# A change to a kernel

A Trainium2 kernel in raw Bass. Each change is traced through the code before it is run; then its result is given, and at the end why.

## The inputs

From the reference program:

~~~python
kernel_name = 'mk_adaln_attn_ffn_d4_seqx_r8_a2a9c1'
~~~

The reference program's inputs, by name, type and shape:

~~~text
x: float32 [4, 256, 256]
fside_BxSxS_0: float32 [4, 256, 256]
cond_512: float32 [4, 64]
L0_cond_w: float32 [256]
L0_cond_u: float32 [256]
L0_attn_w_qkv: float32 [256, 768]
L0_attn_b_qkv: float32 [768]
L0_attn_w_out: float32 [256, 256]
L0_attn_b_out: float32 [256]
L0_cond2_w: float32 [256]
L0_cond2_u: float32 [256]
L0_ffn_gate_w: float32 [16, 256]
L0_ffn_w13: float32 [16, 352, 256]
L0_ffn_w2: float32 [16, 256, 176]
L0_ffn_sw13: float32 [704, 256]
L0_ffn_sw2: float32 [256, 352]
L1_cond_w: float32 [256]
L1_cond_u: float32 [256]
L1_attn_key: float32 [2, 256, 256]
L1_attn_value: float32 [2, 256, 256]
L1_attn_Wqkv: float32 [768, 256]
L1_attn_Wproj: float32 [256, 256]
L1_attn_bproj: float32 [256]
L1_cond2_w: float32 [256]
L1_cond2_u: float32 [256]
L1_ffn_router_w: float32 [8, 256]
L1_ffn_gate_w: float32 [8, 176, 256]
L1_ffn_up_w: float32 [8, 176, 256]
L1_ffn_down_w: float32 [8, 256, 176]
L2_cond_w: float32 [256]
L2_cond_u: float32 [256]
L2_attn_A: float32 [256, 64]
L2_attn_B: float32 [256, 64]
L2_attn_C_w: float32 [256, 256]
L2_attn_C_b: float32 [256]
L2_attn_D_w: float32 [256, 256]
L2_attn_D_b: float32 [256]
L2_attn_log_delta: float32 [256]
L2_cond2_w: float32 [256]
L2_cond2_u: float32 [256]
L2_ffn_w_gate: float32 [1024, 256]
L2_ffn_w_up: float32 [1024, 256]
L2_ffn_w_down: float32 [256, 1024]
L2_ffn_ln_weight: float32 [1024]
L3_cond_w: float32 [256]
L3_cond_u: float32 [256]
L3_attn_Wq: float32 [256, 512]
L3_attn_Wk: float32 [256, 256]
L3_attn_Wv: float32 [256, 256]
L3_attn_Wo: float32 [512, 256]
L3_cond2_w: float32 [256]
L3_cond2_u: float32 [256]
L3_ffn_Wg: float32 [8, 256, 256]
L3_ffn_Wu: float32 [8, 256, 256]
L3_ffn_Wd: float32 [8, 256, 256]
L3_ffn_Ga: float32 [2, 256, 64]
L3_ffn_Gb: float32 [2, 64, 256]
L3_ffn_Ua: float32 [2, 256, 64]
L3_ffn_Ub: float32 [2, 64, 256]
L3_ffn_Da: float32 [2, 256, 64]
L3_ffn_Db: float32 [2, 64, 256]
L3_ffn_Wr: float32 [256, 8]
L3_ffn_temperature: float32 [1]
~~~

## The kernel

This version passes the check below. Parts that the changes do not touch are left out, as marked.

~~~python
from contextlib import ExitStack
import numpy as np
import concourse.bass as bass
from concourse import mybir
F32 = mybir.dt.float32
F32R = mybir.dt.float32r
BF16 = mybir.dt.bfloat16
ALU = mybir.AluOpType
ACT = mybir.ActivationFunctionType
AX = mybir.AxisListType
P = 128
B, T, C = 4, 256, 256
N = B * T
KC = C // P
HALF = N // 2
HEADS, SLOT = 16, 32
GROUPS = HEADS * SLOT // P
CONDS = 8
EXPERT_ROWS = 16
GRANULES = P // EXPERT_ROWS
E30 = float(np.exp(np.float32(30.0)))
MAGIC = float(1.5 * 2 ** 23)
NEG = -1.0e30
CAP = 50.0
L2I = 1024
TILES = N // P
ATTN_COLS = 2 * GROUPS * P + C
G_SLOT = (0, 3, 1, 0, 2, 3, 1, 2)
UNITS = ([(0, 0)] + [u for b in range(B) for u in ((0, b + 1), (1, b)) if u != (0, B)]
# ... lines 30 to 36 stand in the diff
    with ctx:
        def sb(name, shape, dt=F32):
            return ctx.enter_context(nc.sbuf_tensor(name, shape, dt))
        def sem(name):
            return ctx.enter_context(nc.semaphore(name))
        banks = ctx.enter_context(nc.psum_tensor("bank", [P, 8, 512], F32))
        bank = [banks[:, i, :] for i in range(8)]
        x = sb("x", [P, KC, N])
        work = sb("work", [P, 4, N])
        h = work[:, 0:2, :]
        h_hi = sb("h_hi", [P, KC, N], F32R)
        h_lo = sb("h_lo", [P, KC, N], F32R)
        G = sb("G", [P, 4, KC, N])
        side = sb("side", [P, KC, N])
        ek = sb("ek", [P, KC, N])
        ekv = sb("ekv", [P, KC, N])
        wu = sb("wu", [P, 2, KC, CONDS])
        cond_bc = work[:, 3, 0:B * 64].rearrange("p (b d) -> p b d", b=B)
        tf4 = sb("tf4", [P, 4, B])
        ew = sb("ew", [P, 2, KC * CONDS])
        decay = sb("decay", [P, KC, CONDS * B])
        keep = sb("keep", [P, KC, CONDS * B])
        gscale = sb("gscale", [P, 2, B])
        wkv_y = sb("wkv_y", [P, 2, KC, T])
        wkv_e = sb("wkv_e", [P, KC, T])
        wkv_num = sb("wkv_num", [P, KC, T])
        ident = sb("ident", [P, P])
# ... lines 64 to 69 stand in the diff
        turn_bias = sb("turn_bias", [P, 2, GROUPS])
        w_attn = sb("w_attn", [P, KC, ATTN_COLS])
        w_out = sb("w_out", [P, 4, C])
        bias_attn = sb("bias_attn", [P, 8 + KC + KC])
        bias_v = sb("bias_v", [P, C])
        hb = sb("hb", [P, KC, T])
        sum_rows = sb("sum_rows", [P, GROUPS, P])
        sum_pick = sb("sum_pick", [P, GROUPS, P])
        slot_one = sb("slot_one", [P, 1])
        v_sb = sb("v_sb", [P, 2, HEADS * SLOT])
        prob_mem = sb("probs", [P, 8 * 512])
        probs = prob_mem[:, 0:4 * 512].rearrange("p (d k) -> p d k", d=4)
        probs_t = prob_mem[:, 4 * 512:6 * 512].rearrange("p (d k) -> p d k", d=2)
        attn_t = prob_mem[:, 6 * 512:8 * 512].rearrange("p (g t) -> p g t", t=T)
        w_raw = sb("w_raw", [P, 2, 768])
        w_gu_hi = sb("w_gu_hi", [P, 2, 512], F32R)
        w_gu_lo = sb("w_gu_lo", [P, 2, 512], F32R)
        w_d_hi = sb("w_d_hi", [P, 2, 256], F32R)
        w_d_lo = sb("w_d_lo", [P, 2, 256], F32R)
        c_rows = sb("c_rows", [P, 2, N])
        act_s = sb("act_s", [P, 2, 512])
# ... lines 91 to 93 left out
        act_lo = sb("act_lo", [P, 2, 512], F32R)
# ... lines 95 to 109 left out
        qk = c_rows[:, :, :].rearrange("p a (b t) -> p (a b) t", t=T)
        rope_a = act_s[:, 0, :].rearrange("p (g t) -> p g t", g=2)
        rope_b = act_s[:, 1, :].rearrange("p (g t) -> p g t", g=2)
        c_t = prob_mem[0:16, 2 * N:3 * N]
# ... lines 114 to 119 left out
        c_dram = {l: nc.dram_tensor(f"c_{l}", (e, N), F32).ap() for l, e in (("L0", 16), ("L1", 8), ("L3", 8))}
# ... lines 121 to 138 left out
        const_p = sem("const_p")
# ... lines 140 to 152 left out
        def den_dve(dve, o, e=None):
            n, b = UNITS[o]
            tok = slice(b * T, b * T + T)
            e = wkv_e[:, :, :] if e is None else e[:, :, tok]
            dve.wait_ge(wkv_exp, o + 1)
            dve.wait_ge(wkv_bwd, 4 * o + 4)
            dve.scalar_tensor_tensor(out=wkv_num[:, :, :], in0=e, scalar=E30, in1=side[:, :, tok],
# ... lines 160 to 260 left out
            for f in range(2):
                sp.dma_start(w_raw[:, f, :], io["L3_w"][2 * e + f]).then_inc(lora_raw[f], 16)
        def lora_out_sp(sp, e):
            sp.wait_ge(lora_add, 10 * e + 10)
            for f in range(2):
                sp.dma_start(lora_dram[2 * e + f], w_raw[:, f, :]).then_inc(lora_out, 16)
            sp.wait_ge(lora_out, 32 * e + 32)
        def setup_pool(pool):
            pool.memset(ident[:, :], 0.0).then_inc(const_p, 1)
            pool.memset(ident_bf[:, :], 0.0).then_inc(const_p, 1)
            pool.memset(negmask[:, :], 0.0).then_inc(const_p, 1)
            pool.memset(sum_cols[:, :, :], 0.0).then_inc(const_p, 1)
            pool.memset(starts[:, :], 1.0).then_inc(const_p, 1)
            pool.memset(half_c[:, :], -0.5).then_inc(const_p, 1)
            pool.memset(magic_c[:, 0:1], MAGIC).then_inc(const_p, 1)
            pool.memset(magic_c[:, 1:2], -MAGIC).then_inc(const_p, 1)
            pool.memset(floor_c[:, 0:1], -1e-8).then_inc(const_p, 1)
# ... lines 278 to 284 stand in the diff
                pool.affine_select(out=m[:, :], in_=m[:, :], compare_op=ALU.not_equal, fill=1.0, base=0,
                                   pattern=[[-1, P]], channel_multiplier=1).then_inc(const_p, 1)
            sum_pool(pool, 0)
            A0.turn_weights_pool(pool)
            for b in range(1, B):
                tok = slice(b * T, b * T + T)
                pool.wait_ge(setup_a, 5)
                pool.tensor_tensor(ekv[:, :, tok], ek[:, :, tok], side[:, :, tok], ALU.mult).then_inc(setup_p, 1)
            for at in (0, 2 * P):
                m = negmask[:, at:at + P]
                pool.affine_select(out=m, in_=m, compare_op=ALU.is_ge, fill=NEG, base=0,
                                   pattern=[[-1, P]], channel_multiplier=1).then_inc(const_p, 1)
            for g in range(GROUPS):
                pool.memset(sum_cols[:, g, g::GROUPS], 1.0).then_inc(const_p, 1)
                split = sum_rows[:, g, :].rearrange("p (j d) -> p j d", d=SLOT)
                pool.affine_select(out=split, in_=split, compare_op=ALU.not_equal, fill=1.0, base=-g,
                                   pattern=[[-SLOT, P // SLOT], [0, SLOT]], channel_multiplier=1).then_inc(const_p, 1)
                split = sum_pick[:, g, g::GROUPS].rearrange("p (j i) -> p j i", j=P // SLOT)
                pool.affine_select(out=split, in_=split, compare_op=ALU.not_equal, fill=1.0, base=-16,
                                   pattern=[[-SLOT, P // SLOT], [0, SLOT // GROUPS]], channel_multiplier=1).then_inc(const_p, 1)
        def ternary_abs_act(act, i, half):
            if half == 0:
                act.wait_ge(wq_in, 16 * i + 16)
            act.activation(wq_flat[i][:, half * N:half * N + N], wq_raw[:, half * N:half * N + N], ACT.Abs,
# ... lines 309 to 317 left out
        def ternary_round_dve(dve, i, half):
            if half == 0:
                dve.wait_ge(wq_step, 7 * i + 3)
            w = wq_raw[:, half * N:half * N + N]
            dve.tensor_scalar(w, w, wq_stat[:, i, 2:3], MAGIC, ALU.mult, ALU.add).then_inc(wq_step, 1)
        def ternary_clip_dve(dve, i, half):
            dve.wait_ge(wq_step, 7 * i + 4 + half)
            w = wq_raw[:, half * N:half * N + N]
            dve.tensor_scalar(w, w, MAGIC + 1.0, MAGIC - 1.0, ALU.min, ALU.max).then_inc(wq_step, 1)
        def ternary_act(act, i, half):
            act.wait_ge(wq_step, 7 * i + 6 + half)
            a = act.activation(wq_flat[i][:, half * N:half * N + N], wq_raw[:, half * N:half * N + N], ACT.Identity,
# ... lines 330 to 332 left out
        def setup_act(act):
# ... lines 334 to 343 left out
            act.activation(ek[:, :, T:N], ek[:, :, T:N], ACT.Exp).then_inc(setup_a, 1)
# ... lines 345 to 348 left out
            for half in range(2):
                tok = slice(half * HALF, half * HALF + HALF)
                act.activation(work[:, 2:4, tok], x[:, :, tok], ACT.Tanh, scale=0.5).then_inc(n_tanh, 1)
            act.preload_act_table_set("natural_log_exp_and_others")
            act.wait_ge(const_p, 10)
            inv_act(act, 0)
        def setup_dve(dve):
# ... lines 356 to 359 left out
            dve.tensor_scalar(ek[:, :, T:N], side[:, :, T:N], 30.0, None, ALU.min).then_inc(setup_v, 1)
# ... lines 361 to 408 left out
        attn_w = {l: sem(f"{l}_attn_w") for l in ("L0", "L1", "L3")}
# ... lines 410 to 433 left out
        class SoftmaxAttention:
# ... lines 435 to 437 left out
            def __init__(self, name, gate, units, x_ready, x_value, first, causal):
# ... lines 439 to 447 left out
                self.tanh = work[:, 2:4, :] if causal else prob_mem[:, 0:2 * N].rearrange("p (k t) -> p k t", k=KC)
            def mixed(self, b):
                return attn_t if self.causal else work[:, b, :].rearrange("p (g t) -> p g t", t=T)
            def proj_pe(self, pe, b, n):
# ... lines 452 to 458 left out
                if n == 2 and b == 0 and not self.causal:
                    pe.wait_ge(F0.x_done, 4)
# ... lines 461 to 463 left out
                for g in range(2):
                    for kc in range(KC):
                        mm = pe.matmul(to[:, g * T:g * T + T], w_attn[:, kc, (pair * 2 + g) * P:(pair * 2 + g + 1) * P],
                                       self.inputs(b)[:, kc, :], start=(kc == 0), stop=(kc == KC - 1))
                mm.then_inc(n_proj, 1)
            def values_pe(self, pe, b):
                pe.wait_ge(n_added, 4 * (self.first + b) + 1)
                for tt in range(2):
                    for kc in range(KC):
                        mm = pe.matmul(bank[7][:, tt * C:tt * C + C], self.inputs(b)[:, kc, tt * P:tt * P + P],
                                       w_attn[:, kc, 2 * GROUPS * P:ATTN_COLS], start=(kc == 0), stop=(kc == KC - 1))
                mm.then_inc(n_vproj, 1)
            def heads(self, p):
                return ((i, (2 * p + i) // 4, slice(SLOT * ((2 * p + i) % 4), SLOT * ((2 * p + i) % 4) + SLOT)) for i in range(2))
# ... lines 478 to 510 left out
            def scores_t_pe(self, pe, b, g):
# ... lines 512 to 515 left out
                for k, q0, at in self.keys:
                    for j in range(4):
                        rows = slice(SLOT * j, SLOT * j + SLOT)
# ... lines 519 to 562 left out
            def pe(self, pe):
                pe.wait_ge(attn_w[self.name], 32)
                if self.name == "L0":
                    pe.wait_ge(const_p, CONSTS)
# ... lines 567 to 618 left out
            def tanh_act(self, act):
                if not self.causal:
                    for half in range(2):
                        act.wait_ge(self.x_ready, self.x_value + 2 * half)
                        tok = slice(half * HALF, half * HALF + HALF)
                        act.activation(self.tanh[:, :, tok], x[:, :, tok], ACT.Tanh, scale=0.5).then_inc(n_tanh, 1)
# ... lines 625 to 627 left out
            def heads_act(self, act, b, n):
# ... lines 629 to 637 left out
                if pair < 2:
                    a = act.activation(dst, src.rearrange("p (g t) -> p g t", g=2), ACT.Copy, scale=0.25)
# ... lines 640 to 648 left out
            def ctx_act(self, act, b, half):
# ... lines 650 to 653 left out
                act.activation(self.mixed(b)[:, 2 * half:2 * half + 2, :], bank[6].rearrange("p (g t) -> p g t", g=2), ACT.Copy)\
# ... lines 655 to 742 left out
            def turn_weights_pool(self, pool):
                pool.wait_ge(attn_w["L0"], 32)
                w = [w_attn[:, kc, 0:2 * GROUPS * P].rearrange("p (h s) -> p h s", s=SLOT) for kc in range(KC)]
                for kc in range(KC):
                    q, k = w[kc][:, 0:HEADS, :], w[kc][:, HEADS:2 * HEADS, :]
# ... lines 748 to 809 left out
            def dve(self, dve):
                if self.name == "L0":
                    dve.wait_ge(misc_in, 16 * 7)
                    dve.wait_ge(const_p, CONSTS)
# ... lines 814 to 908 left out
        c_copied = sem("c_copied")
# ... lines 910 to 922 left out
        class CappedAttention:
# ... lines 924 to 933 left out
            def values_pe(self, pe, b):
                pe.wait_ge(c_gated, b + 1)
                if b == 1:
                    pe.wait_ge(c_copied, 3)
                if b >= 2:
                    pe.wait_ge(c_normed, 2 * b - 3)
                for tt in range(2):
                    for kc in range(KC):
                        mm = pe.matmul(bank[4][:, tt * C:tt * C + C], hb[:, kc, tt * P:tt * P + P],
                                       w_attn[:, kc, 2 * GROUPS * P:ATTN_COLS], start=(kc == 0), stop=(kc == KC - 1))
                mm.then_inc(c_vproj, 1)
            def heads_pe(self, pe, b, n):
                to = bank[4] if n == 2 else bank[5]
                if n == 0 and b == 1:
                    pe.wait_ge(c_copied, 4)
                if n == 0 and b >= 2:
                    pe.wait_ge(c_normed, 2 * b - 2)
                if n in (1, 3):
                    pe.wait_ge(c_copied, 4 * b + (1 if n == 1 else 2))
# ... lines 953 to 957 left out
                for g in range(2):
                    for kc in range(KC):
                        mm = pe.matmul(to[:, g * T:g * T + T], w_attn[:, kc, (pair * 2 + g) * P:(pair * 2 + g + 1) * P],
                                       hb[:, kc, :], start=(kc == 0), stop=(kc == KC - 1))
                mm.then_inc(c_proj, 1)
            def scores_pe(self, pe, b, g):
# ... lines 964 to 968 left out
                for k, q0, at in self.KEYS:
                    for j in range(4):
                        rows = slice(SLOT * j, SLOT * j + SLOT)
# ... lines 972 to 974 left out
            def mix_pe(self, pe, b, g):
# ... lines 976 to 984 left out
                for k, q0, at in self.KEYS:
                    for j in range(4):
                        rows, v0 = slice(SLOT * j, SLOT * j + SLOT), b % 2 * C + (4 * g + j) // 2 * SLOT
                        pe.matmul(bank[6][rows, q0:T], v_sb[:, k, v0:v0 + SLOT], p[:, j, at:at + T - q0],
                                  start=(k == 0), stop=(k == 1), tile_position=(0, SLOT * j))
                for k, q0, at in self.KEYS:
                    for j in range(4):
                        rows = slice(SLOT * j, SLOT * j + SLOT)
# ... lines 993 to 995 left out
            def spread_pe(self, pe, b):
                pe.wait_ge(c_inv, b + 1)
                for half in range(2):
                    if b < B - 1:
                        pe.wait_ge(c_copied, 4 * (b + 1) + 3 + half)
                    elif half == 0:
# ... lines 1002 to 1015 left out
            def pe(self, pe):
                pe.wait_ge(attn_w["L3"], 32)
# ... lines 1018 to 1051 left out
            def heads_act(self, act, b, n):
# ... lines 1053 to 1056 left out
                act.activation(self.qk[b % 2][:, 2 * pair:2 * pair + 2, :], src.rearrange("p (g t) -> p g t", g=2), ACT.Copy)\
                   .then_inc(c_copied, 1)
# ... lines 1059 to 1067 left out
            def ctx_act(self, act, b, g):
# ... lines 1069 to 1071 left out
                act.activation(self.mixed[b % 2][:, g, :], bank[6][:, 0:T], ACT.Copy).then_inc(c_ctx, 1)
            def act(self, act):
# ... lines 1074 to 1100 left out
                F3.tanh_act(act, 0)
# ... lines 1102 to 1114 left out
            def rope_dve(self, dve, b, n):
# ... lines 1116 to 1121 left out
                dve.wait_ge(c_copied, 4 * b + n + 1)
# ... lines 1123 to 1140 left out
            def dve(self, dve):
# ... lines 1142 to 1170 left out
                F3.gate_h_dve(dve, 0)
                self.norm_dve(dve, B - 1)
                F3.low_h_dve(dve, 0)
# ... lines 1174 to 1192 left out
            sem("ffn_c_turned"),
            sem("ffn_c_copied"),
            sem("ffn_c_out"),
            sem("ffn_x_done"),
        ]
        chunk_sems = [
            sem("ffn_gu_hi"),
            sem("ffn_gu_lo"),
            sem("ffn_d_hi"),
            sem("ffn_d_lo"),
            sem("ffn_gate_mm"),
            sem("ffn_up_mm"),
            sem("ffn_down"),
            sem("ffn_silu"),
            sem("ffn_act_hi"),
            sem("ffn_mul"),
# ... lines 1209 to 1214 stand in the diff
                self.before = before
                self.name, self.gate, self.order, self.plain, self.E, self.rows = name, gate, order, plain, experts, rows
                self.chunks = len(order)
                self.units, self.unit_from, self.x_ready, self.x_value, self.route_at = units, unit_from, x_ready, x_value, route_at
                self.sources = sources
                s = lambda n: sem(f"{name}_ffn_{n}")
                self.tanh, self.gated, self.hi, self.lo, self.logits, self.c_turned, self.c_copied, self.c_out, self.x_done = ffn_sems
                self.r_step, self.r_act = s("r_step"), s("r_act")
                self.w_in, self.c_in = [s("w_in0"), s("w_in1")], [s("c_in0"), s("c_in1")]
# ... lines 1224 to 1229 stand in the diff
                self.logit_bank = bank[7 if name == "L3" else 4]
                self.early = name != "L1"
                first = c_rows[:, 0, :].rearrange("p (k t) -> p k t", k=KC) if name == "L3" else h[:, :, 0:HALF]
                self.h = (first, h[:, :, HALF:N])
            def count(self, p, half):
                return 2 * (self.c0 + p) + half + 1
            def weights(self, p, half):
                return 2 * (self.w0 + p - self.plain) + half + 1
            def pieces(self, p):
                r0 = self.order[p] * P
# ... lines 1240 to 1246 stand in the diff
                    sp.wait_ge(self.gu_lo, self.c0 + p - 1)
                sp.dma_start(w_raw[:, p % 2, :], self.sources(self.order[p])).then_inc(self.w_in[p % 2], 16)
            def load_c(self, sp, p):
                if p >= self.plain + 2:
                    sp.wait_ge(self.weighted, self.weights(p - 2, 1))
                for r0, r1, e in self.pieces(p):
                    sp.dma_start(c_rows[r0:r1, p % 2, :], c_dram[self.name][e].unsqueeze(0).to_broadcast([r1 - r0, N]))\
                      .then_inc(self.c_in[p % 2], 16)
            def prefetch_sp(self, sp):
                if self.before is not None:
                    sp.wait_ge(self.d_lo, self.c0)
                    sp.wait_ge(self.gu_lo, self.c0)
                for p in (0, 1):
                    self.load_w(sp, p)
            def sp(self, sp):
                self.load_w(sp, 2)
                self.load_w(sp, 3)
# ... lines 1264 to 1271 stand in the diff
                    if 4 <= p < self.chunks:
                        self.load_w(sp, p)
                    if self.name == "L0":
                        for i in range(3):
                            if p == TERNARY[i] + 3:
                                wq_sum_sp(sp, i)
                            if p == TERNARY[i] + 4:
                                wq_back_sp(sp, i)
                            if p == TERNARY[i] + 8 and i < 2:
                                wq_load_sp(sp, i + 1)
            def three(self, pe, o, w_hi, w_lo, r_hi, r_lo, start, stop):
# ... lines 1283 to 1305 stand in the diff
                    pe.wait_ge(L.d_lo, L.c0 + p + 1)
                if p == 0 and half == 0:
                    pe.wait_ge(L.r_step, 1 if L.name != "L3" else 2)
                    if not L.plain:
                        pe.wait_ge(L.c_copied, 2 * L.k + 2)
                pe.wait_ge(L.act_lo, L.count(p, half))
                for m in range(KC):
                    w = slice(m * P, m * P + P)
                    mm = L.three(pe, bank[4 + 2 * m + half][:, :], w_d_hi[:, slot, w], w_d_lo[:, slot, w],
                                 act_hi[:, half, :], act_lo[:, half, :], p == 0, p == L.chunks - 1)
                mm.then_inc(L.down, 1)
            def logits_pe(self, pe, half):
                L, E = self, self.E
                pe.wait_ge(L.gated, 2 * L.k + half + 1)
                for i in range(4):
                    tt = 4 * half + i
                    for kc in range(KC):
                        mm = pe.matmul(L.logit_bank[:, tt * E:tt * E + E], L.h[half][:, kc, i * P:i * P + P],
                                       w_route[:, L.route_at, kc, 0:E], start=(kc == 0), stop=(kc == KC - 1))
                if half:
                    mm.then_inc(L.logits, 1)
            def turn_pe(self, pe):
                L, E = self, self.E
                if L.plain:
                    pe.wait_ge(L.act_lo, L.count(1, 0))
                pe.wait_ge(L.r_step, L.route_steps)
                for half in range(2):
                    for tt in range(4):
# ... lines 1334 to 1339 stand in the diff
                if L.early:
                    L.gate_up_pe(pe, 0, 0)
                    L.logits_pe(pe, 1)
                else:
                    L.logits_pe(pe, 1)
                    L.gate_up_pe(pe, 0, 0)
                L.gate_up_pe(pe, 0, 1)
                if L.plain:
                    L.gate_up_pe(pe, 1, 0)
                    L.down_pe(pe, 0, 0)
                    L.gate_up_pe(pe, 1, 1)
                    L.down_pe(pe, 0, 1)
                    L.turn_pe(pe)
                    L.down_pe(pe, 1, 0)
                    pe.wait_ge(L.c_copied, 2 * L.k + 2)
                    L.gate_up_pe(pe, 2, 0)
                    L.gate_up_pe(pe, 2, 1)
                    L.down_pe(pe, 1, 1)
                else:
                    if L.name == "L1":
                        L.turn_pe(pe)
                    L.gate_up_pe(pe, 1, 0)
# ... lines 1362 to 1372 stand in the diff
            def split_gu_act(self, act, p):
                act.wait_ge(self.w_in[p % 2], 16 * (p // 2) + 16)
                if p >= 2:
                    act.wait_ge(self.up_mm, self.count(p - 2, 1))
                act.activation(w_gu_hi[:, p % 2, :], w_raw[:, p % 2, 0:512], ACT.Copy).then_inc(self.gu_hi, 1)
            def split_d_act(self, act, p):
                if p >= 2:
                    act.wait_ge(self.down, self.count(p - 2, 1))
# ... lines 1381 to 1386 stand in the diff
                    act.wait_ge(self.mul, self.count(p, half))
                else:
                    act.wait_ge(self.weighted, self.weights(p, half))
                if p:
                    act.wait_ge(self.down, self.count(p - 1, half))
                act.activation(act_hi[:, half, :], self.product(p, half), ACT.Copy).then_inc(self.act_hi, 1)
            def extra_act(self, act, p, half):
                unit, i, _ = self.at(p, half)
                if unit is not None and i == 4:
                    scale_act(act, 0, unit)
                    scale_act(act, 1, unit)
                if self.name == "L0":
                    for t in range(3):
                        if p == TERNARY[t]:
                            ternary_abs_act(act, t, half)
                        if p == TERNARY[t] + 5:
                            ternary_act(act, t, half)
            def tanh_act(self, act, half):
# ... lines 1405 to 1411 left out
                act.activation(L.h[half], x[:, :, half * HALF:half * HALF + HALF], ACT.Tanh, scale=0.5).then_inc(L.tanh, 1)
            def split_h_act(self, act, half):
                act.wait_ge(self.gated, 2 * self.k + half + 1)
                act.activation(h_hi[:, :, half * HALF:half * HALF + HALF], self.h[half], ACT.Copy).then_inc(self.hi, 1)
            def act(self, act):
# ... lines 1417 to 1430 left out
                    last.then_inc(wkv_exp, B)
                if not L.early:
                    L.tanh_act(act, 0)
                L.tanh_act(act, 1)
                if not L.early:
                    L.split_h_act(act, 0)
                L.split_h_act(act, 1)
                L.route_act(act)
                L.silu_act(act, 0, 0)
                L.silu_act(act, 0, 1)
                if not L.plain:
                    if L.name == "L1":
                        L.copies_act(act)
                    L.silu_act(act, 1, 0)
                    L.split_gu_act(act, 2)
                    L.silu_act(act, 1, 1)
# ... lines 1447 to 1453 stand in the diff
                    L.hi_act(act, 0, 0)
                    L.silu_act(act, 1, 0)
                    L.split_gu_act(act, 2)
                    L.hi_act(act, 0, 1)
                    L.silu_act(act, 1, 1)
                    L.hi_act(act, 1, 0)
                    L.copies_act(act)
                for p in range(2, n):
                    L.silu_act(act, p, 0)
                    L.split_d_act(act, p)
                    if p + 1 < n:
                        L.split_gu_act(act, p + 1)
                    L.hi_act(act, p - 1, 1)
                    L.extra_act(act, p, 0)
                    L.silu_act(act, p, 1)
                    L.hi_act(act, p, 0)
                    L.extra_act(act, p, 1)
                L.hi_act(act, n - 1, 1)
            def copies_act(self, act):
                L = self
                for half in range(2):
                    act.wait_ge(L.c_turned, 2 * L.k + half + 1)
                    act.activation(c_t[0:L.E, half * HALF:half * HALF + HALF], bank[L.turn_banks[half]][0:L.E, :], ACT.Copy)\
                       .then_inc(L.c_copied, 1)
# ... lines 1478 to 1481 left out
            def gu_pool(self, pool, p):
                pool.wait_ge(self.gu_hi, self.c0 + p + 1)
                pool.tensor_tensor(w_gu_lo[:, p % 2, :], w_raw[:, p % 2, 0:512], w_gu_hi[:, p % 2, :].bitcast(F32), ALU.subtract)\
# ... lines 1485 to 1514 left out
                        scan_dve(dve, True, point - 5, unit)
                    if point == 7:
                        den_dve(dve, unit, G[:, G_SLOT[UNITS[unit][0]], :, :])
                    if point in (8, 9):
                        inv_dve(dve, point - 8, unit)
                if self.name == "L0":
                    for t in range(3):
                        if p == TERNARY[t] + 3 and half + k == 0:
                            ternary_scale_dve(dve, t)
                        if p == TERNARY[t] + 3 and k == 1:
                            ternary_round_dve(dve, t, half)
                        if p == TERNARY[t] + 4 and k == 1:
                            ternary_clip_dve(dve, t, half)
            def product(self, p, half):
                return bank[2 * half + 1][:, :] if p or self.plain else act_m[:, half, :]
            def weigh_dve(self, dve, p, half):
# ... lines 1531 to 1543 stand in the diff
                    dve.wait_ge(L.up_mm, L.count(p, half))
                else:
                    dve.wait_ge(L.weighted, L.weights(p, half))
                dve.wait_ge(L.silu, L.count(p, half))
                dve.tensor_tensor(L.product(p, half), bank[2 * half + 1][:, :], act_s[:, half, :], ALU.mult).then_inc(L.mul, 1)
            def lo_dve(self, dve, p, half):
                L = self
                dve.wait_ge(L.act_hi, L.count(p, half))
                dve.tensor_tensor(act_lo[:, half, :], L.product(p, half), act_hi[:, half, :].bitcast(F32), ALU.subtract)\
                   .then_inc(L.act_lo, 1)
            def gate_h_dve(self, dve, half):
                L = self
                dve.wait_ge(L.tanh, 2 * L.k + half + 1)
                dve.wait_ge(g_done, UNITS.index((L.gate, 2 * half + 1)) + 1)
                dve.scalar_tensor_tensor(out=L.h[half], in0=L.h[half], scalar=1.0,
                                         in1=G[:, G_SLOT[L.gate], :, half * HALF:half * HALF + HALF],
                                         op0=ALU.add, op1=ALU.mult).then_inc(L.gated, 1)
            def low_h_dve(self, dve, half):
                L, tok = self, slice(half * HALF, half * HALF + HALF)
                dve.wait_ge(L.gated, 2 * L.k + half + 1)
                dve.wait_ge(L.hi, 2 * L.k + half + 1)
                dve.tensor_tensor(h_lo[:, :, tok], L.h[half], h_hi[:, :, tok].bitcast(F32), ALU.subtract).then_inc(L.lo, 1)
            def dve(self, dve):
# ... lines 1567 to 1577 left out
                if L.plain:
# ... lines 1579 to 1607 left out
                for half in range(2):
                    dve.wait_ge(L.down, L.count(L.chunks - 1, half))
                    for m in range(KC):
                        xs = x[:, m, half * HALF:half * HALF + HALF]
                        dve.tensor_tensor(xs, bank[4 + 2 * m + half][:, :], xs, ALU.add).then_inc(L.x_done, 1)
            def tab(self, i):
                return route[:, i, 0:TILES * self.E].rearrange("p (t e) -> p t e", e=self.E)
            def done(self, dve, ins):
# ... lines 1616 to 1629 left out
            def count_dve(self, dve, out, src):
                reset = starts[:, 0:128] if self.E == 16 else starts[:, 128:192]
                self.done(dve, dve.tensor_tensor_scan(route[:, out, 0:TILES * self.E], reset, route[:, src, 0:TILES * self.E],
                                                      0.0, ALU.mult, ALU.add))
            def route0_dve(self, dve):
                L, do, tb = self, lambda ins: self.done(dve, ins), self.tab
# ... lines 1636 to 1638 left out
                if L.name == "L3":
# ... lines 1640 to 1653 left out
                elif L.name == "L1":
# ... lines 1655 to 1679 left out
            def route1_dve(self, dve):
                L, do, tb = self, lambda ins: self.done(dve, ins), self.tab
# ... lines 1682 to 1690 left out
                elif L.name == "L3":
# ... lines 1692 to 1702 left out
            def route2_dve(self, dve):
                L, do, tb = self, lambda ins: self.done(dve, ins), self.tab
                if L.name == "L3":
# ... lines 1706 to 1714 left out
            def route_act(self, act):
# ... lines 1716 to 1719 left out
                elif L.name == "L1":
# ... lines 1721 to 1729 left out
            def route_steps(self):
                return dict(L0=24, L1=15, L3=39)[self.name]
# ... lines 1732 to 1738 left out
        C_B, D_B, LOG_DELTA, DECAY, AB = (slice(KC * i, KC * i + KC) for i in range(5))
        def mixer_pe(pe):
            pe.wait_ge(cd_w, 16)
            for half in range(2):
                tok = slice(half * HALF, half * HALF + HALF)
                pe.wait_ge(mixer_gated, half + 1)
                for m in range(KC):
                    for col, first in ((C, 4), (0, 0)):
                        if half == 0 and first == 0:
                            pe.wait_ge(lora_add, 10)
                        for kc in range(KC):
                            mm = pe.matmul(bank[first + 2 * m + half][:, :], w_attn[:, kc, col + m * P:col + m * P + P],
                                           h[:, kc, tok], start=(kc == 0), stop=(kc == KC - 1))
                        mm.then_inc(mixer_mm, 1)
        def mixer_act(act):
            for half in range(2):
                tok = slice(half * HALF, half * HALF + HALF)
                act.wait_ge(F1.x_done, 6 + 2 * half)
                act.activation(h[:, :, tok], x[:, :, tok], ACT.Tanh, scale=0.5).then_inc(mixer_tanh, 1)
            act.activation(scan_c[:, DECAY], scan_c[:, LOG_DELTA], ACT.Sigmoid, scale=-1.0).then_inc(mixer_sig, 1)
            for half in range(2):
                for m in range(KC):
# ... lines 1761 to 1763 left out
                    act.activation(c_rows[:, m, half * HALF:half * HALF + HALF], bank[4 + 2 * m + half][:, :], ACT.Sigmoid,
                                   bias=scan_c[:, D_B][:, m:m + 1]).then_inc(mixer_sig, 1)
        def mixer_gate_dve(dve, half):
            tok = slice(half * HALF, half * HALF + HALF)
            dve.wait_ge(mixer_tanh, half + 1)
            dve.scalar_tensor_tensor(out=h[:, :, tok], in0=h[:, :, tok], scalar=1.0, in1=G[:, G_SLOT[4], :, tok],
                                     op0=ALU.add, op1=ALU.mult).then_inc(mixer_gated, 1)
        def mixer_dve(dve):
# ... lines 1772 to 1774 left out
            for half in range(2):
                tok = slice(half * HALF, half * HALF + HALF)
                for m in range(KC):
# ... lines 1778 to 1781 left out
                    dve.scalar_tensor_tensor(out=c_rows[:, m, tok], in0=bank[2 * m + half][:, :], scalar=scan_c[:, C_B][:, m:m + 1],
                                             in1=c_rows[:, m, tok], op0=ALU.add, op1=ALU.mult).then_inc(mixer_step, 1)
                dve.wait_ge(mixer_step, 2 + 6 * half + 2)
                for b in (2 * half, 2 * half + 1):
                    for m in range(KC):
                        dve.tensor_tensor_scan(h[:, m, b * T:b * T + T], scan_c[:, DECAY][:, m:m + 1].to_broadcast([P, T]),
                                               c_rows[:, m, b * T:b * T + T], 0.0, ALU.mult, ALU.add).then_inc(mixer_step, 1)
# ... lines 1789 to 1826 left out
        def bit_tanh_act(act, half):
            tok = slice(half * HALF, half * HALF + HALF)
            act.wait_ge(mixer_x, 4 * half + 4)
            act.activation(h[:, :, tok], x[:, :, tok], ACT.Tanh, scale=0.5).then_inc(bit_tanh, 1)
        def bit_gate_dve(dve, half):
            tok = slice(half * HALF, half * HALF + HALF)
            dve.wait_ge(bit_tanh, half + 1)
            dve.scalar_tensor_tensor(out=h[:, :, tok], in0=h[:, :, tok], scalar=1.0, in1=G[:, G_SLOT[5], :, tok],
                                     op0=ALU.add, op1=ALU.mult).then_inc(bit_gated, 1)
        def bit_pe(pe):
            for half in range(2):
                pe.wait_ge(bit_gated, half + 1)
                for tt in range(4 * half, 4 * half + 4):
                    for kc in range(KC):
                        mm = pe.transpose(bank[BIT_BANKS[tt // 2]][:, (tt % 2) * C + kc * P:(tt % 2) * C + kc * P + P],
                                          h[:, kc, tt * P:tt * P + P], ident[:, :])
                    if tt % 2:
                        mm.then_inc(bit_turned, 1)
            def turn_q(half):
                pe.wait_ge(bit_q, half + 1)
                for kc in range(KC):
                    for i in range(4):
                        mm = pe.transpose(bank[4 + half][:, :].bitcast(BF16)[:, kc * HALF + i * P:kc * HALF + i * P + P],
                                          hq_bf[:, half * 4 + i, kc * P:kc * P + P], ident_bf[:, :])
# ... lines 1851 to 1853 left out
            def gate_up(t):
# ... lines 1855 to 1858 left out
                for n, w, done in ((0, wq_g, bit_gate), (1, wq_u, bit_up)):
                    for half in range(2):
                        for kc in range(KC):
                            mm = pe.matmul(bank[2 * n + half][:, :], hq_t[:, kc, DSZ(t * P, P)], w[:, kc, half * 512:half * 512 + 512],
                                           start=(kc == 0), stop=(kc == KC - 1))
                        mm.then_inc(done, 1)
# ... lines 1865 to 1887 left out
        def bit_act(act):
            bit_tanh_act(act, 1)
            def copy_q(half):
                act.wait_ge(bit_q_turned, half + 1)
                act.activation(hq_t[:, :, half * HALF:half * HALF + HALF],
                               bank[4 + half][:, :].bitcast(BF16).rearrange("p (k t) -> p k t", k=KC), ACT.Copy).then_inc(bit_q_copied, 1)
            copy_q(0)
            def silu(t):
# ... lines 1896 to 1903 left out
            def tile(t, ahead):
# ... lines 1905 to 1909 left out
                act.activation(h2_t[:, :, :].rearrange("p a b -> p (a b)"), bank[4][:, :].bitcast(BF16), ACT.Copy).then_inc(bit_q2_copied, 1)
# ... lines 1911 to 1915 left out
            tile_loop(act, silu, tile)
# ... lines 1917 to 1920 left out
        def bit_dve(dve):
            def scales(half):
                at, base = slice(4 * half, 4 * half + 4), 11 * half
# ... lines 1924 to 1996 left out
        A1 = SoftmaxAttention("L1", 2, ((16, 17), (18, 19), (20, 21), (22, 23)), F0.x_done, 2, B, False)
# ... lines 1998 to 2000 left out
        F3 = Experts("L3", 7, list(range(16)), 0, 8, 256, [], 0, c_x_done, B, 2,
                     lambda c: lora_dram[c] if c < 4 else io["L3_w"][c], F1, 2)
        out_done = sem("out_done")
        block = ctx.enter_context(nc.Block())
        @block.sync
        def _(sp):
# ... lines 2007 to 2009 left out
            sp.dma_start(w_attn[:, :, :], io["L1_w_attn"]).then_inc(attn_w["L1"], 16)
            sp.dma_start(w_out[:, :, :], io["L1_w_out"]).then_inc(attn_w["L1"], 16)
            F0.sp(sp)
            F1.prefetch_sp(sp)
            sp.wait_ge(n_out, 2 * B)
            sp.dma_start(w_attn[:, :, 0:2 * C], io["L2_cd"]).then_inc(cd_w, 16)
            sp.dma_start(ln_bc, io["L2_ln"].unsqueeze(0).to_broadcast([P, L2I])).then_inc(ln_in, 16)
            F1.sp(sp)
            sp.wait_ge(F1.d_lo, F1.c0 + F1.chunks)
            sp.wait_ge(F1.gu_lo, F1.c0 + F1.chunks)
            lora_sp(sp, 0)
            lora_out_sp(sp, 0)
            lora_sp(sp, 1)
            sp.wait_ge(mixer_mm, 8)
            sp.dma_start(w_attn[:, :, :], io["L3_w_attn"]).then_inc(attn_w["L3"], 16)
            sp.dma_start(w_out[:, :, :], io["L3_w_out"]).then_inc(attn_w["L3"], 16)
# ... lines 2026 to 2034 stand in the diff
            A0.act(act)
            F0.act(act)
            A1.act(act)
            F1.act(act)
            mixer_act(act)
            bit_act(act)
            A3.act(act)
            F3.act(act)
        @block.vector
        def _(dve):
            setup_dve(dve)
            A0.dve(dve)
            F0.dve(dve)
            A1.dve(dve)
            F1.dve(dve)
            mixer_gate_dve(dve, 0)
# ... lines 2051 to 2055 left out
            F3.dve(dve)
        @block.tensor
        def _(pe):
# ... lines 2059 to 2066 left out
            F3.pe(pe)
        @block.gpsimd
        def _(pool):
# ... lines 2070 to 2076 left out
            F3.pool(pool)
# ... lines 2078 to 2083 left out
def expert_chunks(gate, up, down):
# ... lines 2085 to 2087 left out
    for n, w in enumerate((gate, up)):
# ... lines 2089 to 2101 left out
        half = dims // 2
# ... lines 2103 to 2105 left out
def kernel(**inputs):
# ... lines 2107 to 2111 left out
    arrays["x"] = halves(v["x"].reshape(N, C).T)
    arrays["side"] = halves(v["fside_BxSxS_0"].reshape(N, C).T)
# ... lines 2114 to 2147 left out
    half = 176
# ... lines 2149 to 2163 left out
    out = nc.dram_tensor("out", (P, KC, N), F32, kind="ExternalOutput").ap()
# ... lines 2165 to 2167 left out
    return np.ascontiguousarray(y.transpose(1, 0, 2).reshape(C, N).T.reshape(B, T, C))
~~~

## The check

Each version is built for the chip and then run in the instruction-level simulator with its race detector on. The run must end, and the outputs must be finite and agree with the reference within bounds. A version can fail by a data race, a semaphore race, a deadlock, NaN or inf, wrong values, a read of memory that it has not written, or a refusal by the build. The simulator fills memory that was never written with NaN and refuses most reads of bytes that still belong to an earlier tile.

## Change 1, to the kernel above

~~~diff
--- before.py
+++ after.py
@@ -30,7 +30,7 @@
          + [(n, b) for n in (2, 3) for b in range(B)] + [(n, b) for b in range(B) for n in (4, 5)]
          + [(n, b) for n in (6, 7) for b in range(B)])
 TERNARY = (2, 10, 18)
-CONSTS = 30
+CONSTS = 31
 DSZ = bass.ds
 def build(nc, io, out):
     ctx = ExitStack()
@@ -64,6 +64,7 @@
         ident_bf = sb("ident_bf", [P, P], BF16)
         negmask = sb("negmask", [P, 3 * P], BF16)
         starts = sb("starts", [P, 3 * 64])
+        one_row = sb("one_row", [1, P])
         rope = sb("rope", [P, 4, T])
         turn_tab = sb("turn_tab", [P, 2, T])
         turn_rows = sb("turn_rows", [P, 2])
@@ -278,7 +279,8 @@
             pool.memset(floor_c[:, 1:2], 1e-8).then_inc(const_p, 1)
             pool.memset(sum_rows[:, :, :], 0.0).then_inc(const_p, 1)
             pool.memset(sum_pick[:, :, :], 0.0).then_inc(const_p, 1)
-            pool.wait_ge(const_p, 12)
+            pool.memset(one_row[:, :], 1.0).then_inc(const_p, 1)
+            pool.wait_ge(const_p, 13)
             pool.memset(starts[:, 0:128:16], 0.0).then_inc(const_p, 1)
             pool.memset(starts[:, 128:192:8], 0.0).then_inc(const_p, 1)
             for m in (ident, ident_bf):
@@ -1209,6 +1211,9 @@
             sem("ffn_act_lo"),
             sem("ffn_weighted"),
         ]
+        FIRST_BANKS = (7, 5)
+        first_mm = sem("first_mm")
+        first_copied = sem("first_copied")
         class Experts:
             PERIOD = 10
             def __init__(self, name, gate, order, plain, experts, rows, units, unit_from, x_ready, x_value, route_at, sources, before, k):
@@ -1224,6 +1229,7 @@
                 (self.gu_hi, self.gu_lo, self.d_hi, self.d_lo, self.gate_mm, self.up_mm, self.down, self.silu, self.act_hi,
                  self.mul, self.act_lo, self.weighted) = chunk_sems
                 self.k = k
+                self.loaded = 2 if name == "L3" else plain
                 self.c0 = before.c0 + before.chunks if before is not None else 0
                 self.w0 = before.w0 + before.chunks - before.plain if before is not None else 0
                 self.turn_banks = (0, 1) if plain else (5, 6)
@@ -1240,7 +1246,7 @@
                 return [(max(e * self.rows, r0) - r0, min((e + 1) * self.rows, r0 + P) - r0, e)
                         for e in range(self.E) if e * self.rows < r0 + P and (e + 1) * self.rows > r0]
             def c_loads(self, p):
-                return 16 * sum(len(self.pieces(q)) for q in range(self.plain, p + 1) if q % 2 == p % 2)
+                return 16 * sum(len(self.pieces(q)) for q in range(self.loaded, p + 1) if q % 2 == p % 2)
             def load_w(self, sp, p):
                 if p >= 2:
                     sp.wait_ge(self.d_lo, self.c0 + p - 1)
@@ -1264,8 +1270,8 @@
                 sp.wait_ge(self.c_copied, 2 * self.k + 2)
                 sp.dma_start(c_dram[self.name], c_t[0:self.E, :]).then_inc(self.c_out, 16)
                 sp.wait_ge(self.c_out, 16 * self.k + 16)
-                for p in (0, 1):
-                    self.load_c(sp, self.plain + p)
+                for p in range(self.loaded, self.plain + 2):
+                    self.load_c(sp, p)
                 for p in range(3, self.chunks + 1):
                     if p > self.plain + 2:
                         self.load_c(sp, p - 1)
@@ -1283,23 +1289,32 @@
                 pe.matmul(o, w_hi, r_hi, start=start, stop=False)
                 pe.matmul(o, w_lo, r_hi, start=False, stop=False)
                 return pe.matmul(o, w_hi, r_lo, start=False, stop=stop)
-            def gate_up_pe(self, pe, p, half):
-                L, slot = self, p % 2
+            def gate_pe(self, pe, p, half):
+                L = self
                 if half == 0:
                     pe.wait_ge(L.gu_lo, L.c0 + p + 1)
                 if p:
-                    pe.wait_ge(L.mul, L.count(p - 1, half))
+                    pe.wait_ge(L.silu, L.count(p - 1, half))
                 else:
                     pe.wait_ge(L.lo, 2 * L.k + half + 1)
+                L.rows_pe(pe, p, half, 0).then_inc(L.gate_mm, 1)
+            def up_pe(self, pe, p, half):
+                L = self
+                if p:
+                    pe.wait_ge(L.mul, L.count(p - 1, half))
+                if p > (0 if L.plain else 1):
+                    pe.wait_ge(L.act_lo, L.count(p - 1, half))
+                L.rows_pe(pe, p, half, 1).then_inc(L.up_mm, 1)
+            def rows_pe(self, pe, p, half, n):
                 tok = slice(half * HALF, half * HALF + HALF)
-                for n, done in enumerate((L.gate_mm, L.up_mm)):
-                    if n and p > (0 if L.plain else 1):
-                        pe.wait_ge(L.act_lo, L.count(p - 1, half))
-                    for kc in range(KC):
-                        w = slice((2 * n + kc) * P, (2 * n + kc) * P + P)
-                        mm = L.three(pe, bank[2 * half + n][:, :], w_gu_hi[:, slot, w], w_gu_lo[:, slot, w],
-                                     h_hi[:, kc, tok], h_lo[:, kc, tok], kc == 0, kc == KC - 1)
-                    mm.then_inc(done, 1)
+                for kc in range(KC):
+                    w = slice((2 * n + kc) * P, (2 * n + kc) * P + P)
+                    mm = self.three(pe, bank[2 * half + n][:, :], w_gu_hi[:, p % 2, w], w_gu_lo[:, p % 2, w],
+                                    h_hi[:, kc, tok], h_lo[:, kc, tok], kc == 0, kc == KC - 1)
+                return mm
+            def gate_up_pe(self, pe, p, half):
+                self.gate_pe(pe, p, half)
+                self.up_pe(pe, p, half)
             def down_pe(self, pe, p, half):
                 L, slot = self, p % 2
                 if half == 0:
@@ -1334,6 +1349,15 @@
                         mm = pe.transpose(bank[L.turn_banks[half]][0:E, tt * P:tt * P + P],
                                           route[:, 0, (half * 4 + tt) * E:(half * 4 + tt + 1) * E], ident[:, :])
                     mm.then_inc(L.c_turned, 1)
+            def first_weights_pe(self, pe):
+                pe.wait_ge(self.c_copied, 2 * self.k + 2)
+                for half in range(2):
+                    pe.matmul(bank[FIRST_BANKS[half]][:, :], one_row[0:1, :], c_t[0:1, half * HALF:half * HALF + HALF],
+                              start=True, stop=True).then_inc(first_mm, 1)
+            def first_weights_act(self, act, half):
+                act.wait_ge(first_mm, half + 1)
+                act.activation(c_rows[:, 1, half * HALF:half * HALF + HALF], bank[FIRST_BANKS[half]][:, :], ACT.Copy)\
+                   .then_inc(first_copied, 1)
             def pe(self, pe):
                 L = self
                 L.logits_pe(pe, 0)
@@ -1362,11 +1386,19 @@
                     L.gate_up_pe(pe, 1, 1)
                     if L.name == "L3":
                         L.turn_pe(pe)
+                    L.gate_pe(pe, 2, 0)
+                    if L.name == "L3":
+                        L.first_weights_pe(pe)
+                    L.gate_pe(pe, 2, 1)
                     L.down_pe(pe, 0, 0)
+                    if L.name == "L3":
+                        pe.wait_ge(first_copied, 2)
                     L.down_pe(pe, 0, 1)
                 for p in range(3 if L.plain else 2, L.chunks):
                     for half in range(2):
-                        L.gate_up_pe(pe, p, half)
+                        if p > 2:
+                            L.gate_pe(pe, p, half)
+                        L.up_pe(pe, p, half)
                         L.down_pe(pe, p - 1, half)
                 for half in range(2):
                     L.down_pe(pe, L.chunks - 1, half)
@@ -1381,6 +1413,8 @@
                 act.activation(w_d_hi[:, p % 2, :], w_raw[:, p % 2, 512:768], ACT.Copy).then_inc(self.d_hi, 1)
             def silu_act(self, act, p, half):
                 act.wait_ge(self.gate_mm, self.count(p, half))
+                if p:
+                    act.wait_ge(self.mul, self.count(p - 1, half))
                 act.activation(act_s[:, half, :], bank[2 * half][:, :], ACT.Silu).then_inc(self.silu, 1)
             def hi_act(self, act, p, half):
                 if p or self.plain:
@@ -1447,7 +1481,11 @@
                     if L.name == "L3":
                         L.copies_act(act)
                     L.hi_act(act, 0, 0)
+                    if L.name == "L3":
+                        L.first_weights_act(act, 0)
                     L.hi_act(act, 0, 1)
+                    if L.name == "L3":
+                        L.first_weights_act(act, 1)
                     L.extra_act(act, 1, 0)
                     L.hi_act(act, 1, 0)
                 else:
@@ -1531,13 +1569,20 @@
                 L, m = self, self.product(p, half)
                 if p < L.plain:
                     return
-                if half == 0:
-                    dve.wait_ge(L.c_in[p % 2], L.c_loads(p))
+                weights = c_rows[:, p % 2, half * HALF:half * HALF + HALF]
+                if p >= L.loaded:
+                    if half == 0:
+                        dve.wait_ge(L.c_in[p % 2], L.c_loads(p))
+                elif p == 0:
+                    dve.wait_ge(first_mm, half + 1)
+                    weights = bank[FIRST_BANKS[half]][:, :]
+                else:
+                    dve.wait_ge(first_copied, half + 1)
                 if p:
                     dve.wait_ge(L.up_mm, L.count(p, half))
                 else:
                     dve.wait_ge(L.mul, L.count(p, half))
-                dve.tensor_tensor(m, m, c_rows[:, p % 2, half * HALF:half * HALF + HALF], ALU.mult).then_inc(L.weighted, 1)
+                dve.tensor_tensor(m, m, weights, ALU.mult).then_inc(L.weighted, 1)
             def mul_dve(self, dve, p, half):
                 L = self
                 if p == 0 or p < L.plain:
@@ -2026,9 +2071,12 @@
             lora_out_sp(sp, 1)
             F3.prefetch_sp(sp)
             F3.sp(sp)
-            sp.wait_ge(F3.x_done, 12)
-            sp.dma_start(out, x[:, :, :]).then_inc(out_done, 16)
-            sp.wait_ge(out_done, 16)
+            sp.wait_ge(F3.x_done, 10)
+            sp.dma_start(out[:, :, 0:HALF], x[:, :, 0:HALF]).then_inc(out_done, 16)
+            for m in range(KC):
+                sp.wait_ge(F3.x_done, 11 + m)
+                sp.dma_start(out[:, m, HALF:N], x[:, m, HALF:N]).then_inc(out_done, 16)
+            sp.wait_ge(out_done, 48)
         @block.scalar
         def _(act):
             setup_act(act)
~~~

### Trace

1. Hunks in order.
 - CONSTS goes 30 to 31.
 - New `one_row` is [1,128] F32.
 - The Pool adds a memset and its wait goes 12 to 13.
 - New `FIRST_BANKS`=(7,5), with `first_mm` and `first_copied`.
 - `self.loaded` is 2 for L3, else `plain`; `c_loads` and the SP's first `load_c` range use it.
 - `gate_up_pe` splits into `gate_pe`, `up_pe` and `rows_pe`.
 - `first_weights_pe` writes banks 7 and 5; `first_weights_act` copies them to `c_rows[:,1]`.
 - For L1 and L3, `gate_pe(2,*)` moves ahead of `down_pe(0,0)`.
 - `silu_act` gains a `mul` wait.
 - ACT gains two copies for L3.
 - `weigh_dve` picks its weights by `p`.
 - The output DMA splits in three.

2. Constants. The memsets ahead of the Pool wait are ident, ident_bf, negmask, sum_cols, starts, half_c, magic x2, floor x2, sum_rows and sum_pick, which is 12; `one_row` makes 13. Then come starts 2, ident 2, negmask 2 and groups 3x4, total 31. `act.wait_ge(const_p, 10)` still names the first ten, because the new memset sits after them. The PE waits for `CONSTS` in L0, so `one_row` is written and visible long before F3. Literal waits on `const_p` in left-out lines cannot be checked.

3. Space. `one_row` reserves 512 bytes per partition. Several tensors are in left-out lines, so the total cannot be formed; the growth is small.

4. Is the new matmul legal and right? `one_row[0:1,:]` and `c_t[0:1, ...]` both start at partition 0, both F32, K=1, M=128, N=512, one bank exactly, `start=True, stop=True`. The result puts row 0 of `c_t` on all 128 partitions. F3 has order 0..15 and rows 256, so `pieces(0)` and `pieces(1)` are both expert 0. Row 0 is right for both chunks, as the DMA would have given.

5. Banks 7 and 5 before the write. Bank 7 holds L3 logits. `first_weights_pe` waits `c_copied` 2k+2, which follows both turns, which follow `r_step` 39; `down_pe`, which also takes bank 7, asks for step 2, so the logit reads are over. Bank 5 is `turn_banks[0]`, and its ACT copy is what `c_copied` counts. Both are free.

6. Could ACT and DVE read one of these banks together? The PSUM page of the Trainium skill says that even read against read on one bank and quadrant collides. DVE reads bank 7 in `weigh_dve(0,0)`. ACT runs `hi_act(0,0)`, which waits `weighted` for (0,0), and only then `first_weights_act(act, 0)`. Likewise `hi_act(0,1)` waits `weighted` (0,1) before bank 5 is copied. So ACT's read follows DVE's in each bank. Bank 7 by ACT beside bank 5 by DVE is two banks.

7. Who overwrites them? `down_pe(0,0)` uses banks 4 and 6; bank 6's copy is covered by `c_copied`. `down_pe(0,1)` uses 5 and 7; it comes after `pe.wait_ge(first_copied, 2)` and waits `act_lo` (0,1), which follows both DVE reads. Ordered.

8. `c_rows`. ACT writes slot 1; L3's `h[0]` is slot 0, so that is not disturbed. Earlier slot 1 users precede the F3 routing that leads to `first_mm`, as far as printed. `weigh_dve(1,half)` waits `first_copied` half+1.
 SP: range(2,2) is empty, then p=3 gives `load_c(2)` into slot 0 after `weighted` for (0,1); the logits, split and low reads of `h[0]` all lie before that. `load_c(3)` writes slot 1 after `weighted` (1,1).
 `c_loads(2)`=16, `c_loads(3)`=16, `c_loads(4)`=32, and the DMAs issued match. For L0 and L1 `loaded` equals `plain`, so nothing changes. Two loads on one `c_in` are separated by `weighted`, two chunks apart.

9. Gate wait weakened from `mul` to `silu`. Outside plain L0's turn, bank 2*half is read only by `silu_act`, so `silu` (p-1,half) frees it. The removed order also protected `act_s`: `silu_act(p)` overwrites what `mul_dve(p-1)` reads. The added `act.wait_ge(self.mul, self.count(p - 1, half))` restores that. With L3 p=1 half 0 the value is 2*c0+1, the first F3 `mul`. `up_pe` keeps `mul` and `act_lo`, so bank 2*half+1 is safe; at p=1 non-plain, the product is in `act_m`, so `mul` alone suffices. For plain L0, `turn_pe` into banks 0 and 1 still follows `act_lo` (1,0), and `gate_up_pe(2,0)` follows `c_copied`.

10. Weight slots. `gate_pe(2,*)` reads slot 0 under chunk 2; `split_gu_act(2)` waited `up_mm` (0,1). Chunk 4 replaces it only after `up_mm` (2,1), and PE matmuls complete in order, so both gates are over by then. In the main loop `if p > 2` skips the gates already issued for p=2, and the plain branch starts at 3, so each gate is issued once.

11. Deadlock at the early gates? PE at `gate_pe(2,0)` needs `silu` (1,0) and `gu_lo` c0+3. ACT reaches `silu_act(1,0)`, `split_gu_act(2)` and `silu_act(1,1)` ahead of any `hi_act` or, for L3, `copies_act`. `silu_act(1,0)` needs `mul` (0,0), which needs only `up_mm` and `silu` of chunk 0; the old gate(1,0) needed it too.
 `split_gu_act(2)` needs `w_in`. `load_w(2)` needs `d_lo` and `gu_lo` of chunk 0, not any down product. The Pool's order is left out; nothing printed puts its chunk 2 gate work behind `down` (0,1).
 Then `first_mm` releases `weigh` (0,*), `hi_act(0,0)`, copy 0, `hi_act(0,1)`, copy 1 and the PE's `first_copied` wait. `hi_act(1,0)` needs `down` (0,0), issued before that wait. No cycle.

12. Later trips, p=8: `silu_act(8,0)` needs `mul` (7,0). Of ACT, DVE needs `silu` (7,0) and at most `act_hi` (6,1), both issued earlier on ACT, and of the PE `up_mm` (7,0). The old gate carried the same requirement. p=15 is alike.

13. Vector operands. `tensor_tensor(m, m, weights)` at p=0 has `act_m` in SBUF and one bank in PSUM, so one PSUM input. At p=1 it has one PSUM and one SBUF.

14. Output. `x_done` is shared: F0 and F1 bring 8, F3 adds 9,10 for half 0 and 11,12 for half 1, m=0 then 1. Wait 10 covers `x[:, :, 0:HALF]`; 11+m covers each remaining piece. Three DMAs give 48, and only the full total is waited for. The ranges are disjoint from DVE's current writes.

15. Weighing. No fault was found. The riskiest new access is ACT's read of banks 7 and 5 beside DVE's, closed by `hi_act`'s `act.wait_ge(self.weighted, ...)` ahead of each copy. What remains open is the left-out Pool order, literal `const_p` waits and the space total. The forecast is a pass.

Verdict before the run: it passes the check (chance of passing: 86 in 100).

### Result

The version passed the check.

## Why change 1 passed

A near version failed with a data race:

~~~text
RaceCondition: Single-core race (core 0)
WRITE(act_s) without proper synchronization with prior op READ(act_s) which is DVE instruction #785, but this WRITE is only synchronized with DVE instructions through #784.
Prior Instruction I-3569 : DVE TensorTensor wait:S[ffn_silu]>=51 out=[dt.float32@work_set+2048:[[4096, 128], [1, 512]]] in=[dt.float32@bank_set+512:[[4096, 128], [1, 512]], dt.float32@act_s_set:[[1024, 128], [1, 512]]] op=AluOpType.mult  update:S[ffn_mul]++1
[cut]
~~~

From that version to this one:

~~~diff
--- before.py
+++ after.py
@@ -1414,4 +1414,6 @@
             def silu_act(self, act, p, half):
                 act.wait_ge(self.gate_mm, self.count(p, half))
+                if p:
+                    act.wait_ge(self.mul, self.count(p - 1, half))
                 act.activation(act_s[:, half, :], bank[2 * half][:, :], ACT.Silu).then_inc(self.silu, 1)
             def hi_act(self, act, p, half):
~~~

Splitting the gate from the up projection changed what a gate waits for: `pe.wait_ge(L.mul, L.count(p - 1, half))` became a wait on `L.silu`. `silu(p-1)` shows that the gate bank has been read, but not that DVE has finished reading `act_s`. The old `mul` wait reached ACT through `gate_mm` and covered both.

The near version lacks only the two added lines in `silu_act`. Its message names DVE #785 (I-3569) reading `act_s` and a later write synchronized only through #784. The read waits `ffn_silu>=51`. Since `count` is 2*(c0+p)+half+1, c0+p is 25 and half is 0. The output is in `work_set`, not in the bank, which fits `act_m` and so p=0 of a non-plain layer. That is likely F1, with the writer `silu_act(1, 0)`; the message is cut before any line that would print the writer.

Later chunks were covered already: `hi_act(p, 0)` waits for `mul` before `silu_act(p+1, 0)` on ACT, and `hi_act(p, 1)` before `silu_act(p+1, 1)`. Non-plain layers run both chunk 1 `silu_act` calls before any `hi_act`, so there only `act.wait_ge(self.mul, self.count(p - 1, half))` orders the write. The rule comes from the code and the message: a buffer's writer must be ordered after its earlier readers, here by a wait.

On a chip. No chip run of this version is shown, and a pass in the simulator leaves that open.

The trace in hindsight. Step 9 decided it: it saw that the removed order also protected `act_s` and named the added `mul` wait as what restores it. It did not narrow the exposure to chunk 1 of the non-plain layers. The final weighing ranked banks 7 and 5 as the riskiest access, while the near version broke at `act_s`. Steps 3, 8, 11 and 12 rested partly on left-out lines: the space total, earlier users of `c_rows` slot 1, the Pool order and the DVE order. Step 2 left open literal `const_p` waits. The pass settles these for the build and the simulator only.

To carry over. When a matmul's wait is weakened to an earlier event, list every buffer the old wait protected indirectly. Check the first chunks by hand, where the steady-state order on the writer's queue may not yet apply.
